# A change to a kernel

A Trainium2 kernel in Tile. Each change is traced through the code before it is run; then its result is given, and at the end why.

## The inputs

From the reference program:

~~~python
kernel_name = 'mk_macaron_d1_jaxref_r4_0ed17a'
~~~

The reference program's inputs, by name, type and shape:

~~~text
L0_attn_x: float32 [4, 1024, 512]
L0_attn_W_in: float32 [2048, 512]
L0_attn_conv_w: float32 [1024, 4]
L0_attn_conv_b: float32 [1024]
L0_attn_Wx: float32 [160, 1024]
L0_attn_dt_ln_w: float32 [128]
L0_attn_b_ln_w: float32 [16]
L0_attn_c_ln_w: float32 [16]
L0_attn_Wdt: float32 [1024, 128]
L0_attn_dt_bias: float32 [1024]
L0_attn_A: float32 [1024, 16]
L0_attn_D: float32 [1024]
L0_attn_Wout: float32 [512, 1024]
L0_ffn_gate_w: float32 [1408, 512]
L0_ffn_up_w: float32 [1408, 512]
L0_ffn_down_w: float32 [512, 1408]
L0_ffn_gate_s: float32 [1408]
L0_ffn_up_s: float32 [1408]
L0_ffn_down_s: float32 [512]
~~~

## The kernel

This version passes the check below.

~~~python
from contextlib import ExitStack
import concourse.bass as bass
import concourse.tile as tile
from concourse import mybir
from concourse.masks import make_identity
from concourse._compat import with_exitstack
F32 = mybir.dt.float32
AF = mybir.ActivationFunctionType
ALU = mybir.AluOpType
PSUM = bass.MemoryType.PSUM
P = 128
B, L, H = 4, 1024, 512
I, N, K, R = 1024, 16, 4, 128
INTER = 1408
EPS = 1e-5
KH = H // P
NI = I // P
NF = INTER // P
T = 256
J = T // P
CPB = L // T
NCS = B * CPB
Q = 32
S = P // Q
NS = N // S
BC = 2 * N
RO = R + BC
HEAD = 10
LEAD = 13
RING = 15
@with_exitstack
def macaron_kernel(ctx: ExitStack, tc: tile.TileContext, a: dict, out: bass.AP):
    nc = tc.nc
    const = ctx.enter_context(tc.tile_pool(name="const", bufs=1))
    small = ctx.enter_context(tc.tile_pool(name="small", bufs=4))
    p1 = ctx.enter_context(tc.tile_pool(name="p1", bufs=1))
    p2 = ctx.enter_context(tc.tile_pool(name="p2", bufs=2))
    p3 = ctx.enter_context(tc.tile_pool(name="p3", bufs=3))
    p4 = ctx.enter_context(tc.tile_pool(name="p4", bufs=4))
    p8 = ctx.enter_context(tc.tile_pool(name="p8", bufs=8))
    ring = ctx.enter_context(tc.tile_pool(name="ring", bufs=RING))
    dram = ctx.enter_context(tc.tile_pool(name="scratch", bufs=1, space=bass.MemoryType.DRAM))
    dram4 = ctx.enter_context(tc.tile_pool(name="scratch4", bufs=4, space=bass.MemoryType.DRAM))
    ps_a = ctx.enter_context(tc.tile_pool(name="ps_a", bufs=4, space=PSUM))
    ps_y = ctx.enter_context(tc.tile_pool(name="ps_y", bufs=1, space=PSUM))
    ps_m = ctx.enter_context(tc.tile_pool(name="ps_m", bufs=3, space=PSUM))
    yps = ps_y.tile([P, 2, T], F32, name="yps")
    ident = const.tile([P, P], F32, name="ident")
    make_identity(nc, ident)
    neg_half = const.tile([P, 4], F32, name="neg_half")
    nc.gpsimd.memset(neg_half, -0.5)
    fold = const.tile([P, Q], F32, name="fold")
    nc.vector.tensor_tensor(fold, ident[:, 0:Q], ident[:, Q : 2 * Q], ALU.add)
    for s in range(2, S):
        nc.vector.tensor_tensor(fold, fold, ident[:, s * Q : (s + 1) * Q], ALU.add)
    gate_s = const.tile([P, NF], F32, name="gate_s")
    up_s = const.tile([P, NF], F32, name="up_s")
    conv_w = const.tile([P, NI, K], F32, name="conv_w")
    conv_b = const.tile([P, NI], F32, name="conv_b")
    dt_b = const.tile([P, NI], F32, name="dt_b")
    d_w = const.tile([P, NI], F32, name="d_w")
    a_w = const.tile([P, NI * S, NS], F32, name="a_w")
    ln_w = const.tile([P, RO], F32, name="ln_w")
    ds2 = const.tile([P, H], F32, name="ds2")
    w_x = const.tile([P, NI, RO], F32, name="w_x")
    w_dt = const.tile([P, I], F32, name="w_dt")
    state = const.tile([P, NI * S, NS], F32, name="state")
    g_all = const.tile([P, NI, T], F32, name="g")
    back = const.tile([P, KH, K - 1], F32, name="back")
    def load_small():
        nc.scalar.dma_start(out=gate_s, in_=a["gate_s"])
        nc.scalar.dma_start(out=up_s, in_=a["up_s"])
        for t, n in ((conv_w, "conv_w"), (conv_b, "conv_b"), (dt_b, "dt_bias"), (d_w, "D"), (a_w, "A")):
            nc.scalar.dma_start(out=t, in_=a[n])
        for o, n, m in ((0, "dt_ln_w", R), (R, "b_ln_w", N), (R + N, "c_ln_w", N)):
            nc.scalar.dma_start(out=ln_w[:, o : o + m], in_=a[n].partition_broadcast(P))
        nc.scalar.dma_start(out=ds2, in_=a["down_s"].partition_broadcast(P))
        nc.vector.tensor_scalar(ds2, ds2, 0.5, None, ALU.mult)
    def load(**kw):
        return tc.keep_in_program_order(nc.sync.dma_start(**kw))
    def load_resident():
        load(out=w_x, in_=a["Wx"].rearrange("(k p) o -> p k o", p=P))
        load(out=w_dt, in_=a["Wdt"])
    class Work:
        def __init__(self, cost, vector, emit, blocks=(), until=None, settled=False):
            self.cost, self.vector, self.emit, self.settled = cost, vector, emit, settled
            self.blocks, self.until = blocks, until or self
    queue = []
    given, held = {}, {}
    def fetch():
        while queue and sum(map(len, held.values())) < LEAD:
            w = queue[0]
            got = given.setdefault(id(w), [])
            name, it = w.blocks[len(got)]
            t = ring.tile([P, H], F32, tag="w", name=f"w_{name}")
            load(out=t, in_=a[name][it])
            got.append(t)
            held.setdefault(id(w.until), []).append(t)
            if len(got) == len(w.blocks):
                queue.pop(0)
    stores = []
    def store(out, in_):
        stores.append([0, out, in_])
    def write(age=0):
        while stores and stores[0][0] >= age:
            _, out, in_ = stores.pop(0)
            load(out=out, in_=in_)
    pin = tc.keep_in_program_order
    deferred = []
    def defer(parts, emit):
        deferred.append([parts, emit])
    def passed(entries):
        for e in entries:
            e[0] -= 1
        while deferred and deferred[0][0] <= 0:
            deferred.pop(0)[1]()
    def settle():
        while deferred:
            deferred.pop(0)[1]()
    def do(w):
        if w.settled:
            settle()
        before = list(deferred) if w.cost else []
        if w.blocks:
            got = given.pop(id(w))
            assert len(got) == len(w.blocks)
            w.emit(got)
        else:
            w.emit()
        passed(before)
        held.pop(id(w), None)
        fetch()
        for x in stores:
            x[0] += 1
        write(2)
    NOTHING = Work(0, 0, lambda: None)
    def then(f, *args):
        return Work(0, 0, lambda: f(*args))
    def cols(t):
        return t.rearrange("p (k o) -> p k o", k=KH)
    x1 = [dram.tile([P, H], F32, name=f"x1_{r}") for r in range(B * L // P)]
    x2 = [dram.tile([P, H], F32, name=f"x2_{r}") for r in range(B * L // P)]
    def stats(src, name):
        stt = small.tile([P, nc.vector.BN_STATS_DIM], F32, tag="st", name=f"st{name}")
        mv = small.tile([P, nc.vector.BN_AGGR_DIM], F32, tag="mv", name=f"mv{name}")
        ve = small.tile([P, 1], F32, tag="ve", name=f"ve{name}")
        rs = small.tile([P, 1], F32, tag="rs", name=f"rs{name}")
        nb = small.tile([P, 1], F32, tag="nb", name=f"nb{name}")
        nc.vector.bn_stats(stt, src)
        nc.vector.bn_aggr(mv, stt)
        nc.gpsimd.tensor_scalar(ve, mv[:, 1:2], EPS, None, ALU.add)
        nc.gpsimd.tensor_tensor(rs, ve, neg_half[:, 0:1], ALU.pow)
        nc.gpsimd.tensor_scalar(nb, mv[:, 0:1], rs, -1.0, ALU.mult, ALU.mult)
        xn = p3.tile([P, H], F32, tag="xn", name=f"xn{name}")
        cell = [xn, lambda: pin(nc.scalar.activation(xn, src, AF.Identity, bias=nb, scale=rs))]
        defer(1, lambda: cell[1] and (cell[1](), cell.__setitem__(1, None)))
        return cell
    def flip(cell, dst, name, more=lambda: None):
        xn, norm = cell
        if norm:
            norm()
            cell[1] = None
        tp = ps_m.tile([P, KH, P], F32, tag="mm", name=f"tp{name}")
        for k in range(KH):
            nc.tensor.transpose(tp[:, k, :], xn[:, k * P : (k + 1) * P], ident)
        def out_of():
            pin(nc.scalar.copy(dst, tp))
            more()
        defer(1, out_of)
    class FFN:
        def __init__(self, name, halves):
            self.name, self.halves = name, halves
            self.n = len(halves) * T
            self.x = {}
        def load(self, h):
            if self.halves[h][0] == 2:
                settle()
                write()
            stage, c = self.halves[h]
            for j in range(J):
                r = c * J + j
                t = self.x[h, j] = p8.tile([P, H], F32, tag="xf", name=f"xf{self.name}_{h}_{j}")
                load(out=t, in_=a["x"][r * P : (r + 1) * P, :] if stage == 1 else x2[r])
        def stats(self, h, j):
            return stats(self.x[h, j], f"f{self.name}_{h}_{j}")
        def flip(self, xn, h, j):
            if not hasattr(self, "xT"):
                self.xT = p1.tile([P, KH, 2 * T], F32, tag="fxT", name=f"fxT{self.name}")
            o = h * T + j * P
            flip(xn, self.xT[:, :, o : o + P], f"f{self.name}_{h}_{j}")
        def product(self, name, it, t):
            o = ps_m.tile([P, 2 * T], F32, tag="mm", name=f"{name}{self.name}_{it}")
            w = cols(t)
            for k in range(KH):
                nc.tensor.matmul(
                    o[:, : self.n], lhsT=w[:, k, :], rhs=self.xT[:, k, : self.n],
                    start=(k == 0), stop=(k == KH - 1),
                )
            return o[:, : self.n]
        def gate(self):
            self.done = 0
            def part(it):
                def emit(w):
                    if it == 0:
                        self.hd = p1.tile([P, NF, 2 * T], F32, tag="hd", name=f"hd{self.name}")
                    gp = self.product("gate_w", it, w[0])
                    nc.scalar.activation(
                        self.hd[:, it, : self.n], gp, AF.Copy, scale=gate_s[:, it : it + 1]
                    )
                    if it % 4 == 3 or it == NF - 1:
                        h = self.hd[:, self.done : it + 1, : self.n]
                        nc.scalar.activation(h, h, AF.Silu)
                        self.done = it + 1
                return Work(KH * self.n, 0, emit, [("gate_w", it)], settled=it == 0)
            return [part(it) for it in range(NF)]
        def up(self):
            def part(it):
                def emit(w):
                    up = self.product("up_w", it, w[0])
                    h = self.hd[:, it, : self.n]
                    nc.vector.scalar_tensor_tensor(h, up, up_s[:, it : it + 1], h, ALU.mult, ALU.mult)
                return Work(KH * self.n, self.n, emit, [("up_w", it)])
            return [part(it) for it in range(NF)]
        def down(self):
            parts = [(h, j) for h in range(len(self.halves)) for j in range(J)]
            wd = []
            def part(h, j):
                def emit(w=None):
                    wd.extend(w or [])
                    nm = f"{self.name}_{h}_{j}"
                    op = ps_m.tile([P, H], F32, tag="mm", name=f"fo{nm}")
                    o = h * T + j * P
                    for it in range(NF):
                        nc.tensor.matmul(
                            op, lhsT=self.hd[:, it, o : o + P], rhs=wd[it],
                            start=(it == 0), stop=(it == NF - 1),
                        )
                    x = self.x[h, j]
                    tmp = p2.tile([P, H], F32, tag="tmp", name=f"tmp{nm}")
                    stage, c = self.halves[h]
                    r = c * J + j
                    def scaled():
                        pin(nc.vector.tensor_tensor(tmp, op, ds2, ALU.mult))
                        defer(1, added)
                    def added():
                        pin(nc.gpsimd.tensor_tensor(x, x, tmp, ALU.add))
                        store(x1[r] if stage == 1 else out[r * P : (r + 1) * P, :], x)
                    defer(1, scaled)
                return Work(NF * H, H, emit, [("down_w", it) for it in range(NF)] if h + j == 0 else ())
            r = [part(h, j) for h, j in parts]
            r[0].until, r[0].settled = r[-1], True
            return r
    st = {k: {} for k in range(NCS)}
    def prep_load(k):
        settle()
        write()
        for j in range(J):
            x = st[k]["xi", j] = p4.tile([P, H], F32, tag="xi", name=f"xi{k}_{j}")
            load(out=x, in_=x1[k * J + j])
    def prep_stats(k, j):
        return stats(st[k]["xi", j], f"m{k}_{j}")
    def prep_flip(k, j, xn):
        if j == 0:
            st[k]["xnT"] = p1.tile([P, KH, K - 1 + T], F32, tag="xnT", name=f"mxT{k}")
        xnT = st[k]["xnT"]
        def edges():
            if j == 0 and k % CPB == 0:
                pin(nc.gpsimd.memset(xnT[:, :, 0 : K - 1], 0.0))
            elif j == 0:
                pin(nc.gpsimd.tensor_copy(xnT[:, :, 0 : K - 1], back))
            if j == J - 1:
                pin(nc.gpsimd.tensor_copy(back, xnT[:, :, T : T + K - 1]))
        o = K - 1 + j * P
        flip(xn, xnT[:, :, o : o + P], f"m{k}_{j}", edges)
    def prep_conv(k):
        def part(i):
            def emit(w):
                if i == 0:
                    st[k]["u"] = p2.tile([P, NI, T], F32, tag="u", name=f"u{k}")
                u = st[k]["u"]
                hp = ps_m.tile([P, 512], F32, tag="mm", name=f"hp{k}_{i}")
                w = cols(w[0])
                for kk in range(KH):
                    nc.tensor.matmul(
                        hp[:, : K - 1 + T], lhsT=w[:, kk, :], rhs=st[k]["xnT"][:, kk, :],
                        start=(kk == 0), stop=(kk == KH - 1),
                    )
                nc.scalar.activation(
                    u[:, i, :], hp[:, 0:T], AF.Identity,
                    bias=conv_b[:, i : i + 1], scale=conv_w[:, i, 0:1],
                )
                def taps():
                    for q in range(1, K):
                        pin(nc.vector.scalar_tensor_tensor(
                            u[:, i, :], hp[:, q : q + T], conv_w[:, i, q : q + 1], u[:, i, :],
                            ALU.mult, ALU.add,
                        ))
                    if i == NI - 1:
                        defer(1, lambda: pin(nc.scalar.activation(u, u, AF.Silu)))
                defer(1, taps)
            return Work(KH * T, 4 * T, emit, [("W_in", i)], settled=i == 0)
        return [part(i) for i in range(NI)]
    def prep_params(k):
        d = st[k]
        sn = [None] * J
        parts = ((0, R), (R, N), (R + N, N))
        def product(j):
            def emit():
                if j == 0:
                    d["sp"] = ps_m.tile([P, J, T], F32, tag="mm", name=f"sp{k}")
                sp = d["sp"]
                for i in range(NI):
                    nc.tensor.matmul(
                        sp[:, j, :RO], lhsT=d["u"][:, i, j * P : (j + 1) * P], rhs=w_x[:, i, :],
                        start=(i == 0), stop=(i == NI - 1),
                    )
                if j == J - 1:
                    scaled(sp)
            return Work(NI * RO, H, emit, settled=j == 0)
        def scaled(sp):
            todo = []
            for j in range(J):
                nm = f"{k}_{j}"
                sq = p1.tile([P, RO], F32, tag="sq", name=f"sq{nm}")
                ss = small.tile([P, 3], F32, tag="ss", name=f"ss{nm}")
                rr = small.tile([P, 3], F32, tag="rr", name=f"rr{nm}")
                sn[j] = p2.tile([P, RO], F32, tag="sn", name=f"sn{nm}")
                for q, (o, m) in enumerate(parts):
                    nc.scalar.activation(
                        sq[:, o : o + m], sp[:, j, o : o + m], AF.Square, accum_out=ss[:, q : q + 1]
                    )
                nc.gpsimd.tensor_scalar(ss[:, 0:1], ss[:, 0:1], 1.0 / R, EPS, ALU.mult, ALU.add)
                nc.gpsimd.tensor_scalar(ss[:, 1:3], ss[:, 1:3], 1.0 / N, EPS, ALU.mult, ALU.add)
                nc.gpsimd.tensor_tensor(rr, ss, neg_half[:, 0:3], ALU.pow)
                todo.append((j, rr))
            def weigh():
                for j, rr in todo:
                    for q, (o, m) in enumerate(parts):
                        pin(nc.vector.scalar_tensor_tensor(
                            sn[j][:, o : o + m], sp[:, j, o : o + m], rr[:, q : q + 1],
                            ln_w[:, o : o + m], ALU.mult, ALU.mult,
                        ))
            defer(1, weigh)
        def turn():
            tsT = d["tsT"] = p1.tile([P, T], F32, tag="tsT", name=f"tsT{k}")
            bcT = p1.tile([BC, T], F32, tag="bcT", name=f"bcT{k}")
            t1 = ps_m.tile([P, 2, T], F32, tag="mm", name=f"t1{k}")
            for j in range(J):
                c = slice(j * P, (j + 1) * P)
                nc.tensor.transpose(t1[:, 0, c], sn[j][:, 0:R], ident)
                nc.tensor.transpose(t1[0:BC, 1, c], sn[j][:, R:RO], ident)
            nc.vector.tensor_copy(tsT, t1[:, 0, :])
            nc.vector.tensor_copy(bcT, t1[0:BC, 1, :])
            row = dram4.tile([BC // S, S, T], F32, tag="bcd", name=f"bcd{k}")
            load(out=row.rearrange("g s t -> (g s) t"), in_=bcT)
            bc = d["bc"] = p2.tile([P, BC // S, T], F32, tag="bc", name=f"bc{k}")
            for s in range(S):
                load(
                    out=bc[s * Q : (s + 1) * Q],
                    in_=row[:, s, :].unsqueeze(0).to_broadcast([Q, BC // S, T]),
                )
            d["ready"] = True
        return [product(j) for j in range(J)] + [NOTHING, Work(2 * J * P, H, turn, settled=True)]
    def head(k, i):
        d = st[k]
        nm = f"{k}_{i}"
        dp = ps_m.tile([P, 2, T], F32, tag="mm", name=f"dp{nm}")
        z = p1.tile([P, 2, T], F32, tag="z", name=f"z{nm}")
        e = p1.tile([P, 2, T], F32, tag="e", name=f"e{nm}")
        lg = p1.tile([P, 2, T], F32, tag="lg", name=f"lg{nm}")
        dd = p2.tile([P, 2, 2, T], F32, tag="dd", name=f"dd{nm}")
        de = dd[:, :, 0, :]
        for q in range(2):
            nc.tensor.matmul(
                dp[:, q, :], lhsT=w_dt[:, (i + q) * P : (i + q + 1) * P], rhs=d["tsT"],
                start=True, stop=True,
            )
        for q in range(2):
            nc.scalar.activation(z[:, q, :], dp[:, q, :], AF.Abs, bias=dt_b[:, i + q : i + q + 1])
            nc.scalar.activation(dd[:, q, 0, :], dp[:, q, :], AF.Relu, bias=dt_b[:, i + q : i + q + 1])
        nc.scalar.activation(z, z, AF.Exp, scale=-1.0)
        nc.scalar.activation(lg, z, AF.Ln, bias=1.0)
        def rest():
            pin(nc.gpsimd.tensor_scalar(e, z, 1.0, 1.0, ALU.add, ALU.subtract))
            pin(nc.gpsimd.tensor_tensor(e, e, z, ALU.subtract))
            pin(nc.gpsimd.tensor_tensor(lg, lg, e, ALU.subtract))
            pin(nc.gpsimd.tensor_tensor(de, de, lg, ALU.add))
            pin(nc.gpsimd.tensor_tensor(dd[:, :, 1, :], de, d["u"][:, i : i + 2, :], ALU.mult))
        d["rest", i] = rest
        d["dd", i] = dd[:, 0]
        d["dd", i + 1] = dd[:, 1]
    def rest(k, i):
        st[k]["rest", i]()
    def rows(k, i):
        row = st[k]["row", i] = dram4.tile([S, Q, 2 * T], F32, tag="row", name=f"row{k}_{i}")
        load(out=row.rearrange("j p t -> (j p) t"), in_=st[k]["dd", i].rearrange("p a t -> p (a t)"))
    def spread(k, i):
        rep = st[k]["rep", i] = p2.tile([P, S, 2, T], F32, tag="rep", name=f"rep{k}_{i}")
        for s in range(S):
            load(
                out=rep[s * Q : (s + 1) * Q].rearrange("p j a t -> p j (a t)"),
                in_=st[k]["row", i].rearrange("j p t -> p j t"),
            )
    def gate(k):
        def part(i):
            def emit(w):
                assert k == 0 or ("gated", i) in st[k - 1]
                gp = ps_m.tile([P, 512], F32, tag="mm", name=f"gp{k}_{i}")
                w = cols(w[0])
                for kk in range(KH):
                    nc.tensor.matmul(
                        gp[:, :T], lhsT=w[:, kk, :], rhs=st[k]["xnT"][:, kk, K - 1 :],
                        start=(kk == 0), stop=(kk == KH - 1),
                    )
                nc.scalar.copy(g_all[:, i, :], gp[:, :T])
                if i == NI - 1:
                    nc.scalar.activation(g_all, g_all, AF.Silu)
            return Work(KH * T, 0, emit, [("W_in", NI + i)])
        return [part(i) for i in range(NI)]
    def unit(k, i, g):
        d = st[k]
        rep = d["rep", i]
        first, last = k % CPB == 0, k % CPB == CPB - 1
        nm = f"{k}_{i}_{g}"
        b0 = i * S
        if g == 0:
            d["yp"] = yps[:, i % 2, :]
        yp = d["yp"]
        pr = p3.tile([P, S, T], F32, tag="pr", name=f"pr{nm}")
        for h in range(0, S, 2):
            hs = slice(h, h + 2)
            da = ps_a.tile([P, 2, T], F32, tag="da", name=f"da{nm}_{h}")
            sb = p4.tile([P, 2, T], F32, tag="sb", name=f"sb{nm}_{h}")
            for j in range(2):
                nc.scalar.activation(
                    da[:, j, :], rep[:, h + j, 0, :], AF.Exp, scale=a_w[:, b0 + h + j, g : g + 1]
                )
            nc.gpsimd.tensor_tensor(
                sb, rep[:, hs, 1, :], d["bc"][:, g : g + 1, :].to_broadcast([P, 2, T]), ALU.mult
            )
            for j in range(2):
                nc.vector.tensor_tensor_scan(
                    da[:, j, :], da[:, j, :], sb[:, j, :],
                    0.0 if first else state[:, b0 + h + j, g : g + 1], ALU.mult, ALU.add,
                )
            if not last:
                nc.scalar.copy(state[:, b0 + h : b0 + h + 2, g : g + 1], da[:, :, T - 1 : T])
            nc.vector.tensor_tensor(
                pr[:, hs, :], da, d["bc"][:, NS + g : NS + g + 1, :].to_broadcast([P, 2, T]), ALU.mult
            )
        summed.append((k, i, g, yp, pr))
    summed = []
    def add_up():
        k, i, g, yp, pr = summed.pop(0)
        for j in range(S):
            nc.tensor.matmul(
                yp[j * Q : (j + 1) * Q, :], lhsT=fold, rhs=pr[:, j, :],
                start=(g == 0), stop=(g == NS - 1),
            )
        if g == NS - 1:
            u = st[k]["u"][:, i, :]
            nc.vector.scalar_tensor_tensor(u, u, d_w[:, i : i + 1], yp, ALU.mult, ALU.add)
    def gated(k, i):
        u = st[k]["u"][:, i, :]
        nc.gpsimd.tensor_tensor(u, u, g_all[:, i, :], ALU.mult)
        st[k]["gated", i] = True
    def tail_load(k):
        for j in range(J):
            x = st[k]["xo", j] = p4.tile([P, H], F32, tag="xi", name=f"xo{k}_{j}")
            load(out=x, in_=x1[k * J + j])
    def tail(k):
        wo = []
        def part(j):
            def emit(w=None):
                wo.extend(w or [])
                assert all(("gated", i) in st[k] for i in range(NI))
                x = st[k]["xo", j]
                op = ps_m.tile([P, H], F32, tag="mm", name=f"op{k}_{j}")
                for i in range(NI):
                    nc.tensor.matmul(
                        op, lhsT=st[k]["u"][:, i, j * P : (j + 1) * P], rhs=wo[i],
                        start=(i == 0), stop=(i == NI - 1),
                    )
                nc.vector.tensor_tensor(x, x, op, ALU.add)
                store(x2[k * J + j], x)
            return Work(NI * H, H, emit, [("Wout", i) for i in range(NI)] if j == 0 else (), settled=j == 0)
        r = [part(j) for j in range(J)]
        r[0].until = r[-1]
        return r
    def weave(xs, by):
        r = []
        for n, w in enumerate(xs):
            r.append(w)
            r += by[n : n + 1]
        return r, by[len(xs) :]
    def flips(f, prep, halves=None):
        seq = []
        if f:
            seq = [(h, j) for h in (range(len(f.halves)) if halves is None else halves) for j in range(J)]
        if prep is not None:
            seq += [(None, j) for j in range(J)]
        xn = {}
        def begin(n):
            if n < len(seq):
                h, j = seq[n]
                xn[n] = prep_stats(prep, j) if h is None else f.stats(h, j)
        def start():
            begin(0)
            begin(1)
        def part(n):
            def emit():
                h, j = seq[n]
                if h is None:
                    prep_flip(prep, j, xn[n])
                else:
                    f.flip(xn[n], h, j)
                begin(n + 2)
            return Work(KH * P, H if n + 2 < len(seq) else 0, emit)
        return [Work(0, 2 * H, start)] + [part(n) for n in range(len(seq))]
    beside = {0: [(1, 1), (1, 2)]}
    for k in range(1, NCS):
        beside[k] = ([(1, k + 2)] if k + 2 < NCS else []) + ([(2, k - 2)] if k >= 2 else [])
    beside[NCS - 2].append((2, NCS - 3))
    beside[NCS - 1] = [(2, NCS - 2)]
    ffn = {k: FFN(k, beside[k]) for k in range(NCS)}
    def late(k):
        return k >= NCS - 2
    def before(k):
        f = ffn[k]
        for h in range(len(f.halves)):
            if not (late(k) and h == len(f.halves) - 1):
                f.load(h)
    def background(k):
        f = ffn[k]
        if k == 0:
            down, turn, params = f.down(), flips(None, 1), prep_params(1)
            ready[k] = params[-1]
            return (
                gate_0[7:] + f.up() + down[:J] + [then(prep_load, 1), turn[0]]
                + weave(down[J:], turn[1:])[0] + [then(before, 1)]
                + weave(prep_conv(1), flips(ffn[1], None))[0] + [NOTHING] + params
            )
        prep = k + 1 if k + 1 < NCS else None
        gates, out_of = gate(k), tail(k - 1)
        turn = flips(None, prep) if prep is not None else []
        conv = params = []
        if prep is not None:
            conv, params = prep_conv(prep), prep_params(prep)
            ready[k] = params[-1]
        parts = [then(tail_load, k - 1)]
        if prep is not None:
            parts.append(then(prep_load, k + 1))
        if late(k):
            parts += [out_of[0], out_of[1], then(f.load, len(f.halves) - 1)]
            own = flips(f, None, [len(f.halves) - 1])
            parts += [gates[0], own[0], gates[1], gates[2], own[1], gates[3], own[2]]
            p = turn + gates[4:]
        else:
            parts += turn[:1]
            p = [NOTHING] * 4 + gates + turn[1:] + out_of
        p = p + conv
        p = [p[n : n + 2] for n in range(0, len(p), 2)] + [[NOTHING]] * 4 + [[w] for w in params]
        turn = []
        if k + 1 < NCS:
            turn = flips(ffn[k + 1], None, range(len(ffn[k + 1].halves) - late(k + 1)))
        tiles = f.gate() + f.up()
        for n, w in enumerate(tiles):
            parts.append(w)
            for q in p[n : n + 1]:
                parts += q
            if n == NF and k + 1 < NCS:
                parts.append(then(before, k + 1))
            if n == len(tiles) - 2:
                parts += turn[:1]
        w, turn = weave(turn[1:2] + f.down(), [NOTHING] + turn[2:])
        return parts + w + turn
    ready = {}
    start = FFN("p", [(1, 0)])
    down, gate_0 = start.down(), ffn[0].gate()
    turn_f, turn_m = flips(ffn[0], None), flips(None, 0)
    front = flips(start, None) + start.gate() + [then(load_resident)] + start.up()
    front += [down[0], turn_f[0], down[1], then(prep_load, 0)] + turn_f[1:] + [gate_0[0], gate_0[1]]
    front += [turn_m[0], gate_0[2]] + turn_m[1:] + weave(prep_conv(0), gate(0))[0]
    front += weave(gate_0[3:7], prep_params(0))[0]
    beside_scan = [background(k) for k in range(NCS)]
    end = FFN("e", [(2, NCS - 1)])
    back_end = [then(tail_load, NCS - 1)] + tail(NCS - 1) + [then(end.load, 0)]
    back_end += flips(end, None) + end.gate() + end.up() + end.down()
    for w in front + [w for b in beside_scan for w in b] + back_end:
        if w.blocks:
            queue.append(w)
    start.load(0)
    load_small()
    fetch()
    ffn[0].load(0)
    ffn[0].load(1)
    for w in front:
        do(w)
    head(0, 0)
    rest(0, 0)
    for i in range(2):
        rows(0, i)
        spread(0, i)
    head(0, 2)
    rest(0, 2)
    units = NI * NS
    unit_t, unit_v = 3 * T // 2, S * 3 * T
    for k in range(NCS):
        more = k + 1 < NCS
        parts, n, done, vector = list(beside_scan[k]), 0, 0, 0
        total = sum(w.cost for w in parts) + units * unit_t
        total_v = sum(w.vector for w in parts) + units * unit_v
        upto = parts.index(ready[k]) + 1 if more else 0
        length = len(parts)
        def step():
            w = parts.pop(0)
            do(w)
            return w.cost, w.vector
        def ahead(tiles):
            return k + (i + tiles) // NI, (i + tiles) % NI
        for i in range(NI):
            for g in range(NS):
                unit(k, i, g)
                if i == 0 and k and not late(k):
                    gated(k - 1, NI - NS + g)
                if len(summed) > 1:
                    add_up()
                n += 1
                done, vector = done + unit_t, vector + unit_v
                while parts and (
                    done * total_v < vector * total
                    or (length - len(parts)) * (units - HEAD) < upto * min(n, units - HEAD)
                ):
                    c, v = step()
                    done, vector = done + c, vector + v
                k2, i2 = ahead(2)
                if i % 2 == 0 and g == 1 and k2 < NCS:
                    rows(k2, i2)
                    rows(k2, i2 + 1)
                k2, i2 = ahead(3)
                if i % 2 == 1 and g == 2 and k2 < NCS:
                    rest(k2, i2)
                if i % 2 == 1 and g == 1 and k2 < NCS:
                    while more and i2 == 0 and ready[k] in parts:
                        c, v = step()
                        done, vector = done + c, vector + v
                    head(k2, i2)
            k2, i2 = ahead(2)
            if k2 < NCS:
                spread(k2, i2)
            if i >= 4:
                gated(k, i - 4)
        add_up()
        if not more or late(k + 1):
            for i in range(NI - NS, NI):
                gated(k, i)
        for w in parts:
            do(w)
    for w in back_end:
        do(w)
    settle()
    write()
def _blocks(w):
    o, h = w.shape
    return w.reshape(o // P, P, h // P, P).transpose(0, 3, 2, 1)
def _columns(v):
    v = v.reshape(-1, P, *v.shape[1:])
    return v.swapaxes(0, 1)
def _scan_blocks(v):
    v = v.reshape(I // Q, Q, NS, S)
    return v.transpose(3, 1, 0, 2).reshape(P, I // Q, NS)
_LAYOUTS = {
    "x": ("L0_attn_x", lambda v: v.reshape(B * L, H)),
    "W_in": ("L0_attn_W_in", _blocks),
    "conv_w": ("L0_attn_conv_w", _columns),
    "conv_b": ("L0_attn_conv_b", _columns),
    "Wx": ("L0_attn_Wx", lambda v: v.T),
    "dt_ln_w": ("L0_attn_dt_ln_w", lambda v: v),
    "b_ln_w": ("L0_attn_b_ln_w", lambda v: v),
    "c_ln_w": ("L0_attn_c_ln_w", lambda v: v),
    "Wdt": ("L0_attn_Wdt", lambda v: v.T),
    "dt_bias": ("L0_attn_dt_bias", _columns),
    "A": ("L0_attn_A", _scan_blocks),
    "D": ("L0_attn_D", _columns),
    "Wout": ("L0_attn_Wout", lambda v: v.T.reshape(NI, P, H)),
    "gate_w": ("L0_ffn_gate_w", _blocks),
    "up_w": ("L0_ffn_up_w", _blocks),
    "down_w": ("L0_ffn_down_w", lambda v: v.T.reshape(NF, P, H)),
    "gate_s": ("L0_ffn_gate_s", _columns),
    "up_s": ("L0_ffn_up_s", _columns),
    "down_s": ("L0_ffn_down_s", lambda v: v),
}
def kernel(**inputs):
    import numpy as np
    import concourse.bacc as bacc
    from concourse.bass_utils import run_bass_kernel_spmd
    nc = bacc.Bacc("TRN2", target_bir_lowering=False, num_devices=1)
    arrays, aps = {}, {}
    for name, (given, layout) in _LAYOUTS.items():
        v = np.ascontiguousarray(layout(np.asarray(inputs[given])))
        arrays[f"in_{name}_dram"] = v
        aps[name] = nc.dram_tensor(f"in_{name}_dram", v.shape, mybir.dt.from_np(v.dtype), kind="ExternalInput").ap()
    out = nc.dram_tensor("out_0_dram", (B * L, H), F32, kind="ExternalOutput").ap()
    with tile.TileContext(nc) as tc:
        macaron_kernel(tc, aps, out)
    r = run_bass_kernel_spmd(nc, [arrays], core_ids=[0])
    return r.results[0]["out_0_dram"].reshape(B, L, H)
~~~

## The check

Each version is built for the chip and then run in the instruction-level simulator with its race detector on. The run must end, and the outputs must be finite and agree with the reference within bounds. A version can fail by a data race, a semaphore race, a deadlock, NaN or inf, wrong values, a read of memory that it has not written, or a refusal by the build. The simulator fills memory that was never written with NaN and refuses most reads of bytes that still belong to an earlier tile. Tile gives a tile its slot at its first write; tiles of one tag take their slots in the order in which the code first writes them, while other ready work may be reordered; a deadlock over slots is found when the kernel is built.

## Change 1, to the kernel above

~~~diff
--- before.py
+++ after.py
@@ -27,6 +27,8 @@
 RO = R + BC
 HEAD = 10
 LEAD = 13
+BEGUN = 7
+THREE = (1, 3, 5, 8, 10, 12)
 RING = 15
 @with_exitstack
 def macaron_kernel(ctx: ExitStack, tc: tile.TileContext, a: dict, out: bass.AP):
@@ -168,26 +170,25 @@
             more()
         defer(1, out_of)
     class FFN:
-        def __init__(self, name, halves):
-            self.name, self.halves = name, halves
-            self.n = len(halves) * T
+        def __init__(self, name, tiles):
+            self.name, self.tiles = name, tiles
+            self.n = len(tiles) * P
             self.x = {}
-        def load(self, h):
-            if self.halves[h][0] == 2:
+        def load(self):
+            if any(stage == 2 for stage, _ in self.tiles):
                 settle()
                 write()
-            stage, c = self.halves[h]
-            for j in range(J):
-                r = c * J + j
-                t = self.x[h, j] = p8.tile([P, H], F32, tag="xf", name=f"xf{self.name}_{h}_{j}")
-                load(out=t, in_=a["x"][r * P : (r + 1) * P, :] if stage == 1 else x2[r])
-        def stats(self, h, j):
-            return stats(self.x[h, j], f"f{self.name}_{h}_{j}")
-        def flip(self, xn, h, j):
+            for t, (stage, r) in enumerate(self.tiles):
+                if t in self.x:
+                    continue
+                x = self.x[t] = p8.tile([P, H], F32, tag="xf", name=f"xf{self.name}_{t}")
+                load(out=x, in_=a["x"][r * P : (r + 1) * P, :] if stage == 1 else x2[r])
+        def stats(self, t):
+            return stats(self.x[t], f"f{self.name}_{t}")
+        def flip(self, xn, t):
             if not hasattr(self, "xT"):
                 self.xT = p1.tile([P, KH, 2 * T], F32, tag="fxT", name=f"fxT{self.name}")
-            o = h * T + j * P
-            flip(xn, self.xT[:, :, o : o + P], f"f{self.name}_{h}_{j}")
+            flip(xn, self.xT[:, :, t * P : (t + 1) * P], f"f{self.name}_{t}")
         def product(self, name, it, t):
             o = ps_m.tile([P, 2 * T], F32, tag="mm", name=f"{name}{self.name}_{it}")
             w = cols(t)
@@ -222,23 +223,20 @@
                 return Work(KH * self.n, self.n, emit, [("up_w", it)])
             return [part(it) for it in range(NF)]
         def down(self):
-            parts = [(h, j) for h in range(len(self.halves)) for j in range(J)]
             wd = []
-            def part(h, j):
+            def part(t):
                 def emit(w=None):
                     wd.extend(w or [])
-                    nm = f"{self.name}_{h}_{j}"
+                    nm = f"{self.name}_{t}"
                     op = ps_m.tile([P, H], F32, tag="mm", name=f"fo{nm}")
-                    o = h * T + j * P
                     for it in range(NF):
                         nc.tensor.matmul(
-                            op, lhsT=self.hd[:, it, o : o + P], rhs=wd[it],
+                            op, lhsT=self.hd[:, it, t * P : (t + 1) * P], rhs=wd[it],
                             start=(it == 0), stop=(it == NF - 1),
                         )
-                    x = self.x[h, j]
+                    x = self.x[t]
                     tmp = p2.tile([P, H], F32, tag="tmp", name=f"tmp{nm}")
-                    stage, c = self.halves[h]
-                    r = c * J + j
+                    stage, r = self.tiles[t]
                     def scaled():
                         pin(nc.vector.tensor_tensor(tmp, op, ds2, ALU.mult))
                         defer(1, added)
@@ -246,8 +244,8 @@
                         pin(nc.gpsimd.tensor_tensor(x, x, tmp, ALU.add))
                         store(x1[r] if stage == 1 else out[r * P : (r + 1) * P, :], x)
                     defer(1, scaled)
-                return Work(NF * H, H, emit, [("down_w", it) for it in range(NF)] if h + j == 0 else ())
-            r = [part(h, j) for h, j in parts]
+                return Work(NF * H, H, emit, [("down_w", it) for it in range(NF)] if t == 0 else ())
+            r = [part(t) for t in range(len(self.tiles))]
             r[0].until, r[0].settled = r[-1], True
             return r
     st = {k: {} for k in range(NCS)}
@@ -482,7 +480,8 @@
                         start=(i == 0), stop=(i == NI - 1),
                     )
                 nc.vector.tensor_tensor(x, x, op, ALU.add)
-                store(x2[k * J + j], x)
+                if k + 1 < NCS:
+                    store(x2[k * J + j], x)
             return Work(NI * H, H, emit, [("Wout", i) for i in range(NI)] if j == 0 else (), settled=j == 0)
         r = [part(j) for j in range(J)]
         r[0].until = r[-1]
@@ -493,107 +492,97 @@
             r.append(w)
             r += by[n : n + 1]
         return r, by[len(xs) :]
-    def flips(f, prep, halves=None):
-        seq = []
-        if f:
-            seq = [(h, j) for h in (range(len(f.halves)) if halves is None else halves) for j in range(J)]
+    def flips(f, prep):
+        seq = [(f, t) for t in range(len(f.tiles))] if f else []
         if prep is not None:
             seq += [(None, j) for j in range(J)]
         xn = {}
         def begin(n):
             if n < len(seq):
-                h, j = seq[n]
-                xn[n] = prep_stats(prep, j) if h is None else f.stats(h, j)
+                of, t = seq[n]
+                xn[n] = of.stats(t) if of else prep_stats(prep, t)
         def start():
             begin(0)
             begin(1)
         def part(n):
             def emit():
-                h, j = seq[n]
-                if h is None:
-                    prep_flip(prep, j, xn[n])
+                of, t = seq[n]
+                if of:
+                    of.flip(xn[n], t)
                 else:
-                    f.flip(xn[n], h, j)
+                    prep_flip(prep, t, xn[n])
                 begin(n + 2)
             return Work(KH * P, H if n + 2 < len(seq) else 0, emit)
         return [Work(0, 2 * H, start)] + [part(n) for n in range(len(seq))]
-    beside = {0: [(1, 1), (1, 2)]}
-    for k in range(1, NCS):
-        beside[k] = ([(1, k + 2)] if k + 2 < NCS else []) + ([(2, k - 2)] if k >= 2 else [])
-    beside[NCS - 2].append((2, NCS - 3))
-    beside[NCS - 1] = [(2, NCS - 2)]
+    first = [(1, r) for r in range(J, NCS * J)]
+    second = [(2, r) for r in range((NCS - 1) * J)]
+    beside = {}
+    for k in range(NCS):
+        m = 3 if k in THREE else 4
+        ones = min(len(first), 4 if k == 0 else 3 if k == 1 else 2)
+        twos = m - ones
+        beside[k] = [first.pop(0) for _ in range(ones)] + [second.pop(0) for _ in range(twos)]
+        done_1 = NCS * J - len(first)
+        assert done_1 >= min(NCS, k + 3) * J
+        assert all(r < (k - 1) * J for stage, r in beside[k] if stage == 2)
+    last = second + [(2, r) for r in range((NCS - 1) * J, NCS * J)]
     ffn = {k: FFN(k, beside[k]) for k in range(NCS)}
-    def late(k):
-        return k >= NCS - 2
-    def before(k):
-        f = ffn[k]
-        for h in range(len(f.halves)):
-            if not (late(k) and h == len(f.halves) - 1):
-                f.load(h)
+    def end_load():
+        for j in range(J):
+            end.x[len(end.tiles) - J + j] = st[NCS - 1]["xo", j]
+        end.load()
     def background(k):
         f = ffn[k]
-        if k == 0:
-            down, turn, params = f.down(), flips(None, 1), prep_params(1)
-            ready[k] = params[-1]
-            return (
-                gate_0[7:] + f.up() + down[:J] + [then(prep_load, 1), turn[0]]
-                + weave(down[J:], turn[1:])[0] + [then(before, 1)]
-                + weave(prep_conv(1), flips(ffn[1], None))[0] + [NOTHING] + params
-            )
         prep = k + 1 if k + 1 < NCS else None
-        gates, out_of = gate(k), tail(k - 1)
+        gates, out_of = gate(k), tail(k - 1) if k else []
         turn = flips(None, prep) if prep is not None else []
         conv = params = []
         if prep is not None:
             conv, params = prep_conv(prep), prep_params(prep)
             ready[k] = params[-1]
-        parts = [then(tail_load, k - 1)]
+        parts = []
+        if k:
+            parts.append(then(tail_load, k - 1))
         if prep is not None:
             parts.append(then(prep_load, k + 1))
-        if late(k):
-            parts += [out_of[0], out_of[1], then(f.load, len(f.halves) - 1)]
-            own = flips(f, None, [len(f.halves) - 1])
-            parts += [gates[0], own[0], gates[1], gates[2], own[1], gates[3], own[2]]
-            p = turn + gates[4:]
-        else:
-            parts += turn[:1]
-            p = [NOTHING] * 4 + gates + turn[1:] + out_of
-        p = p + conv
-        p = [p[n : n + 2] for n in range(0, len(p), 2)] + [[NOTHING]] * 4 + [[w] for w in params]
-        turn = []
-        if k + 1 < NCS:
-            turn = flips(ffn[k + 1], None, range(len(ffn[k + 1].halves) - late(k + 1)))
-        tiles = f.gate() + f.up()
+        parts += turn[:1]
+        p = ([NOTHING] * 4 if k else []) + gates + turn[1:] + out_of + conv
+        tiles = f.gate() + f.up() if k else gate_0[BEGUN:] + f.up()
+        p = [p[n : n + 2] for n in range(0, len(p), 2)]
+        p += [[NOTHING]] * min(4, len(tiles) - len(p) - len(params)) + [[w] for w in params]
+        turn = flips(ffn[k + 1], None) if k + 1 < NCS else []
         for n, w in enumerate(tiles):
             parts.append(w)
             for q in p[n : n + 1]:
                 parts += q
-            if n == NF and k + 1 < NCS:
-                parts.append(then(before, k + 1))
+            if n == len(tiles) - NF and k + 1 < NCS:
+                parts.append(then(ffn[k + 1].load))
+            if n == len(tiles) - NF and k + 1 == NCS:
+                parts.append(then(tail_load, k))
+                parts.append(then(end_load))
             if n == len(tiles) - 2:
                 parts += turn[:1]
         w, turn = weave(turn[1:2] + f.down(), [NOTHING] + turn[2:])
         return parts + w + turn
     ready = {}
-    start = FFN("p", [(1, 0)])
+    start = FFN("p", [(1, r) for r in range(J)])
     down, gate_0 = start.down(), ffn[0].gate()
     turn_f, turn_m = flips(ffn[0], None), flips(None, 0)
     front = flips(start, None) + start.gate() + [then(load_resident)] + start.up()
     front += [down[0], turn_f[0], down[1], then(prep_load, 0)] + turn_f[1:] + [gate_0[0], gate_0[1]]
-    front += [turn_m[0], gate_0[2]] + turn_m[1:] + weave(prep_conv(0), gate(0))[0]
-    front += weave(gate_0[3:7], prep_params(0))[0]
+    front += [turn_m[0], gate_0[2]] + turn_m[1:] + prep_conv(0)
+    front += weave(gate_0[3:BEGUN], prep_params(0))[0]
     beside_scan = [background(k) for k in range(NCS)]
-    end = FFN("e", [(2, NCS - 1)])
-    back_end = [then(tail_load, NCS - 1)] + tail(NCS - 1) + [then(end.load, 0)]
-    back_end += flips(end, None) + end.gate() + end.up() + end.down()
+    end = FFN("e", last)
+    turn = flips(end, None)
+    back_end = tail(NCS - 1) + turn + end.gate() + end.up() + end.down()
     for w in front + [w for b in beside_scan for w in b] + back_end:
         if w.blocks:
             queue.append(w)
-    start.load(0)
+    start.load()
     load_small()
     fetch()
-    ffn[0].load(0)
-    ffn[0].load(1)
+    ffn[0].load()
     for w in front:
         do(w)
     head(0, 0)
@@ -621,7 +610,7 @@
         for i in range(NI):
             for g in range(NS):
                 unit(k, i, g)
-                if i == 0 and k and not late(k):
+                if i == 0 and k:
                     gated(k - 1, NI - NS + g)
                 if len(summed) > 1:
                     add_up()
@@ -651,7 +640,7 @@
             if i >= 4:
                 gated(k, i - 4)
         add_up()
-        if not more or late(k + 1):
+        if not more:
             for i in range(NI - NS, NI):
                 gated(k, i)
         for w in parts:
~~~

### Trace

1. The hunks in order.
- `BEGUN = 7` and `THREE` are new constants for `gate_0` slicing and group sizes.
- `FFN` now holds row tiles `(stage, r)`, with `n = len(tiles) * P`. `load` loads all of them (tag `xf`, `p8`) and skips those already in `self.x`. `flip` writes `xT` columns `t * P`.
- `down` is indexed by `t` (`hd`, `fo` of tag `mm`, `tmp`, stores to `x1` and `out`).
- `tail` drops the `x2` store for the last chunk.
- `flips` walks tiles. `beside` is rebuilt with two asserts. `last` and `end_load` are new, and `end_load` aliases `xo` tiles (tag `xi`, `p4`) into `end.x`.
- `background` has one path for all k. `gate(0)` moves into it, and `tail_load(15)` with `end_load` move into `background(15)`.
- `front`, `end`, `back_end` and the initial loads follow the new interface.
- In the scan loop the `late` conditions on `gated` are removed.

2. Do the asserts in `beside` hold? NCS = 16, `first` has 30 rows (2..31) and `second` has 30 rows (0..29).
- k=0 takes 4 ones (rows 2..5), so `done_1` = 6 >= 6.
- k=1 takes 3 ones, 9 >= 8. From there `done_1` = 2k+7 >= 2k+6.
- At k=12, 31 >= 30. At k=13 one row is left, ones = 1, 32 >= 32.
- Twos for k=2..15 are 2,1,2,1,2,2,1,2,1,2,1,3,4,4, with running totals 2,3,5,6,8,10,11,13,14,16,17,20,24,28.
- The highest row must be below 2(k-1): k=2 has 1 < 2, k=13 has 19 < 24, k=14 has 23 < 26, k=15 has 27 < 28. Both asserts pass.
- `last` = rows 28, 29, 30, 31, so n = 512, which fits `[P, 2 * T]` and one bank.

3. Is `x1` written before `prep_load`? `prep_load(k + 1)` opens `background(k)` and needs rows up to 2k+3 from `ffn[k-1]` or earlier.
- k=0 needs rows 2 and 3. Those belong to `ffn[0]` (`beside[0]` = rows 2..5).
- `ffn[0].down()` is at the end of `background(0)`, in `weave(turn[1:2] + f.down(), ...)`.
- The old k=0 branch placed `then(prep_load, 1)` after `down[:J]`. That branch is removed.
- The new order for k=0 is `parts = [then(prep_load, 1), turn[0], gate_0[7], ...]`.

4. Who writes `x1[2]` and `x1[3]` before that read? The only writer is `store(x1[r] if stage == 1 ...)` in `added`, reached from `down`.
- In `front`, `down` is `start.down()`, with tiles `(1, 0)` and `(1, 1)`, so only `x1[0]` and `x1[1]` are stored.
- Of `ffn[0]`, `front` runs only `turn_f` and `gate_0[0:7]`. Its `up` and `down` have not been emitted.
- `settle()` and `write()` inside `prep_load` flush only what is pending, and no row 2 or 3 store exists yet.
- So `load(out=x, in_=x1[k * J + j])` with k=1 reads `x1_2` and `x1_3` with no earlier write in program order.
- The later store becomes a write after this read, so no schedule puts the data first.
- The assert `done_1 >= min(NCS, k + 3) * J` covers `prep_load(k + 2)` in `background(k + 1)` only. It says nothing of `prep_load(1)`.
- For k >= 1 the rows are there: `done_1` after k-1 is at least 2k+4.
- The fault is a DMA read of a DRAM pool tile that has never been written.

5. Are the `x2` rows ready at `ffn[k + 1].load`? That load sits at n = `len(tiles) - NF`, which is 11 for k >= 1.
- It needs rows below 2k, the output of `tail(k - 1)` in the same background.
- `p` = 4 `NOTHING` + 8 gates + 2 turns + 2 `out_of`, so `out_of` is pair 7, ahead of n=11. `load` then calls `settle()` and `write()`.
- For k=0, n = 15 - 11 = 4, and `ffn[1]` has only stage 1 tiles. This closes.

6. Is every part of `p` reached?
- k=0: gates 8 + turns 2 + conv 8 = 9 pairs, `params` has 4 entries, padding is min(4, 15-9-4) = 2, total 15 = `len(tiles)`.
- k in 1..14: 12 pairs + 4 + 4 = 20 <= 22.
- k=15: 7 pairs + 4. Nothing is dropped.

7. Slots of `xf`, 8 buffers. `ffn[k]` holds up to 4 while `ffn[k + 1]` loads up to 4, which is 8.
- At the start, `start` holds 2 and `ffn[0]` holds 4.
- At k=15, `ffn[15]` holds 4 and `end.load()` loads only t=0 and 1 (rows 28, 29), since t=2 and 3 are preset. Rows 28 and 29 come from `tail(14)` at pairs 5 and 6, flushed by `write()`. The total is 6.

8. Slots of `xi`, 4 buffers, at k=15. `xo14` takes two slots and is released after its store. `xi15` was released after its stats in `background(14)`. `xo15` takes two and lives through `tail(15)`, `end.stats` and `end.down`. No later `xi` tile follows, so there is no cycle. `tail(15)` adds into `x` before `turn` runs the stats in `back_end`, so the residual value is the right one.

9. `gate(0)` and `xnT` (one buffer). The gates read `st[0]["xnT"]` in pairs 0..3, and `prep_flip(1, 0)` first writes the next `xnT` at pair 4, after those reads.
- `gated(0, 0)` runs after i=4, n=20. The pacing rule forces (parts done) x 22 >= upto x n, and upto is nearly the end of the tile list, so the eight gates and the Silu are emitted by then.
- The assert `("gated", i) in st[k - 1]` for k=14 and 15 now follows the same layout as the middle chunks: gates 4..7 come at pairs 4 and 5, with `gated(k - 1, 4 + g)` in the first four units. The exact step count rests on the cost ratio and was not formed here. The four `NOTHING` parts and the order of the gates are those of k=1..13, and at k=14 gates 4..7 lie behind the first quarter of `upto`.

10. Weight ring. `background` is built before the queue, and the queue follows the order of `do`. `down` holds 11 blocks until its last part, with only flips woven in, so 11 <= LEAD = 13 and `fetch` still delivers.

11. Weighing. The one certain fault is step 4: `prep_load(1)` at the head of `background(0)` reads `x1[2]` and `x1[3]` before `ffn[0].down()` stores them. It happens on every schedule and early in the first chunk.
- How it is reported is less certain. Tile gives a tile its slot at its first write, so the build may object to a read that comes first. The simulator may instead carry NaN from the unwritten DRAM into `bn_stats` and chunks 1 to 3. The Trainium skill does not say which.
- The cause in the printed lines is a read of memory that was never written, and the version is expected to fail on that read, with NaN as the next likeliest report.

Verdict before the run: it reads memory that it has not written, or goes out of bounds (chance of passing: 2 in 100).

### Result

The version produced NaN or inf.

~~~text
NonfiniteError: x1_2_120 has 65536 nan elements, 100%
~~~

## Trying a fix

Steps 3 and 4 found this fault: `x1_2` in the message is `x1[2]`, read by `prep_load(1)` before `ffn[0].down()` stores it, and 65536 elements are its whole 128 by 512 tile. A repair can put `prep_load(1)` behind the first two `down` parts.

~~~diff
--- before.py
+++ after.py
@@ -541,4 +541,12 @@
             conv, params = prep_conv(prep), prep_params(prep)
             ready[k] = params[-1]
+        if k == 0:
+            down = f.down()
+            return (
+                weave(gate_0[BEGUN:] + f.up(), gates)[0] + down[:J]
+                + [then(prep_load, 1), turn[0]] + weave(down[J:], turn[1:])[0]
+                + [then(ffn[1].load)]
+                + weave(conv, flips(ffn[1], None))[0] + [NOTHING] + params
+            )
         parts = []
         if k:
~~~

For chunk 0, `down[:J]` stores rows 2 and 3, and `prep_load(1)` settles and writes before it reads them. The eight gates precede both the next `xnT` and `gated(0, 0)`. `xf` needs 4 + 3 of 8 buffers, and the held `down_w` blocks are 11 against `LEAD` 13. The remaining risk is a fault in the new late chunks or in `end_load` that the NaN hid; their rows, gate order and `xi` slots appear sound. Chance of passing: 87 in 100.

The patched version passed the check.

The run confirms that `x1` rows 2 and 3 are stored before chunk 1 loads them, and that the late chunks and `end_load` build and give right values; the patched version was not run on a chip. The patch cures the fault. It gives up the single path through `background` for chunk 0, whose `if k` forms behind the new `return` are now dead, while the three- and four-row groups stay.

## Why change 1 failed

The rule comes from the code and the check: a scratch row must be stored before it is loaded, and the simulator fills memory that was never written with NaN. Before the change, the `k == 0` branch of `background` protected the load by its place after `down[:J]`; the load's own `settle()` and `write()` then issued both stores ahead of it.

A chip would be harmed too (not run): the code loads stale HBM bytes as the input of chunk 1.

The trace in hindsight. The cause was reached, by steps 3 and 4. Step 11 ranked the report wrongly: the build did not object, and the NaN report names the scratch tile itself, not a result after `bn_stats`.

Step 5 holds: `out_of` is pair 7 for k=1..14, with 14 entries before it. For k=15 there are no turns, and the 12 entries before it make it pair 6. Step 7 is false on this point: "`tail(14)` at pairs 5 and 6"; it is pair 6 alone. Step 9's pacing was left unsummed; the build got through its asserts, which settles that doubt for k=1..15. For k=0 the patched version has another list, and it passed as well. The trace named no second fault, and the run of the patched version showed none.

To carry over. When a special first-trip branch is merged into the general path, check for that trip which work writes each scratch row and whether its store is issued before the load. An assert on counts may cover only the later trips.
